# Reordering the last layernorm-1 pair turns inside the peeled first FFN tile, on the tensor, scalar and vector engines

A Trainium2 kernel in raw Bass, reviewed for correctness before it was run.

## The reference

~~~python
import numpy as np
import jax
import jax.numpy as jnp
def _softmax(x, axis=-1):
    return jax.nn.softmax(x, axis=axis)
def _gelu(x):
    return jax.nn.gelu(x, approximate=True)
def _silu(x):
    return jax.nn.silu(x)
def _sigmoid(x):
    return jax.nn.sigmoid(x)
def _layernorm(x, axis=-1, eps=1e-05):
    m = jnp.mean(x, axis=axis, keepdims=True)
    v = jnp.var(x, axis=axis, keepdims=True)
    return (x - m) / jnp.sqrt(v + eps)
def _scatter_add(tgt, idx, src, axis=0):
    return tgt.at[idx].add(src)
def _segment_sum(src, seg, n):
    return jax.ops.segment_sum(src, seg, n)
kernel_name = 'mk_seq_postln_d1_jaxref_r8_68060a'
def setup_inputs(seed: int=0):
    np.random.seed(seed)
    _w = jnp.asarray
    def _L0_attn_setup():
        import math
        import jax, jax.numpy as jnp
        import numpy as np
        D, DK, DV = (128, 128, 128)
        B, S = (4, 256)
        key = jax.random.key(seed)
        ks = jax.random.split(key, 4)
        std_qk = math.sqrt(2.0 / (D + DK))
        std_v = math.sqrt(2.0 / (D + DV))
        return {'X': jax.random.normal(ks[0], (B, S, D), dtype=jnp.float32), 'W_q': jax.random.normal(ks[1], (D, DK), dtype=jnp.float32) * std_qk, 'W_k': jax.random.normal(ks[2], (D, DK), dtype=jnp.float32) * std_qk, 'W_v': jax.random.normal(ks[3], (D, DV), dtype=jnp.float32) * std_v, 'b_q': jnp.zeros((DK,), dtype=jnp.float32), 'b_k': jnp.zeros((DK,), dtype=jnp.float32), 'b_v': jnp.zeros((DV,), dtype=jnp.float32)}
    _L0_attn_in = _L0_attn_setup()
    def _L0_ffn_setup():
        import jax, jax.numpy as jnp
        import numpy as np
        D_IN, D_HID = (128, 512)
        def _ternary(key, shape):
            return jax.random.randint(key, shape, -1, 2).astype(jnp.float32)
        def _tlin(x, w, s):
            return jnp.einsum('bsi,oi->bso', x, w) * s
        key = jax.random.key(seed)
        ks = jax.random.split(key, 12)
        inv = lambda fan: 1.0 / np.sqrt(fan).astype(np.float32)
        return {'x': jax.random.normal(ks[0], (4, 256, D_IN), dtype=jnp.float32), 'w1_w': _ternary(ks[1], (D_HID, D_IN)), 'w1_s': jax.random.uniform(ks[2], (D_HID,), dtype=jnp.float32) * inv(D_IN), 'w2_w': _ternary(ks[3], (D_HID, D_IN)), 'w2_s': jax.random.uniform(ks[4], (D_HID,), dtype=jnp.float32) * inv(D_IN), 'h1_w': _ternary(ks[5], (D_HID, D_HID)), 'h1_s': jax.random.uniform(ks[6], (D_HID,), dtype=jnp.float32) * inv(D_HID), 'h2_w': _ternary(ks[7], (D_HID, D_HID)), 'h2_s': jax.random.uniform(ks[8], (D_HID,), dtype=jnp.float32) * inv(D_HID), 'w3_w': _ternary(ks[9], (D_IN, D_HID)), 'w3_s': jax.random.uniform(ks[10], (D_IN,), dtype=jnp.float32) * inv(D_HID)}
    _L0_ffn_in = _L0_ffn_setup()
    _d = {'L0_attn_X': _L0_attn_in['X'], 'L0_attn_W_q': _L0_attn_in['W_q'], 'L0_attn_W_k': _L0_attn_in['W_k'], 'L0_attn_W_v': _L0_attn_in['W_v'], 'L0_attn_b_q': _L0_attn_in['b_q'], 'L0_attn_b_k': _L0_attn_in['b_k'], 'L0_attn_b_v': _L0_attn_in['b_v'], 'L0_ffn_w1_w': _L0_ffn_in['w1_w'], 'L0_ffn_w1_s': _L0_ffn_in['w1_s'], 'L0_ffn_w2_w': _L0_ffn_in['w2_w'], 'L0_ffn_w2_s': _L0_ffn_in['w2_s'], 'L0_ffn_h1_w': _L0_ffn_in['h1_w'], 'L0_ffn_h1_s': _L0_ffn_in['h1_s'], 'L0_ffn_h2_w': _L0_ffn_in['h2_w'], 'L0_ffn_h2_s': _L0_ffn_in['h2_s'], 'L0_ffn_w3_w': _L0_ffn_in['w3_w'], 'L0_ffn_w3_s': _L0_ffn_in['w3_s']}
    _x0 = _d['L0_attn_X']
    _d['L0_attn_X'] = jax.random.normal(jax.random.fold_in(jax.random.key(seed), 1), (2, 1024, 128), dtype=_x0.dtype)
    del _x0
    return _d
def reference(L0_attn_X, L0_attn_W_q, L0_attn_W_k, L0_attn_W_v, L0_attn_b_q, L0_attn_b_k, L0_attn_b_v, L0_ffn_w1_w, L0_ffn_w1_s, L0_ffn_w2_w, L0_ffn_w2_s, L0_ffn_h1_w, L0_ffn_h1_s, L0_ffn_h2_w, L0_ffn_h2_s, L0_ffn_w3_w, L0_ffn_w3_s):
    def _L0_attn_ref(X, W_q, W_k, W_v, b_q, b_k, b_v):
        import math
        import jax, jax.numpy as jnp
        import numpy as np
        D, DK, DV = (128, 128, 128)
        B, S = (4, 256)
        scale = 1.0 / math.sqrt(DK)
        Q = X @ W_q + b_q
        K = X @ W_k + b_k
        V = X @ W_v + b_v
        A = jnp.einsum('bsd,btd->bst', Q, K) * scale
        A = jax.nn.softmax(A, axis=2)
        return jnp.einsum('bst,btv->bsv', A, V)
    def _L0_ffn_ref(x, w1_w, w1_s, w2_w, w2_s, h1_w, h1_s, h2_w, h2_s, w3_w, w3_s):
        import jax, jax.numpy as jnp
        import numpy as np
        D_IN, D_HID = (128, 512)
        def _ternary(key, shape):
            return jax.random.randint(key, shape, -1, 2).astype(jnp.float32)
        def _tlin(x, w, s):
            return jnp.einsum('bsi,oi->bso', x, w) * s
        h = jax.nn.silu(_tlin(x, w1_w, w1_s)) * _tlin(x, w2_w, w2_s)
        h = jax.nn.gelu(_tlin(h, h1_w, h1_s), approximate=False)
        h = jax.nn.gelu(_tlin(h, h2_w, h2_s), approximate=False)
        return _tlin(h, w3_w, w3_s)
    x = L0_attn_X
    x = _layernorm(x + _L0_attn_ref(x, L0_attn_W_q, L0_attn_W_k, L0_attn_W_v, L0_attn_b_q, L0_attn_b_k, L0_attn_b_v), axis=-1)
    x = _layernorm(x + _L0_ffn_ref(x, L0_ffn_w1_w, L0_ffn_w1_s, L0_ffn_w2_w, L0_ffn_w2_s, L0_ffn_h1_w, L0_ffn_h1_s, L0_ffn_h2_w, L0_ffn_h2_s, L0_ffn_w3_w, L0_ffn_w3_s), axis=-1)
    return x
_drawn_inputs = setup_inputs
def setup_inputs(seed=0):
    import zlib
    import numpy as np
    out = dict(_drawn_inputs(seed))
    spreads = {'L0_attn_b_q': (0.0, 0.8), 'L0_attn_b_k': (0.0, 0.8), 'L0_attn_b_v': (0.0, 0.1)}
    factors = {'L0_ffn_w1_w': 8.0,
     'L0_ffn_w1_s': 8.0,
     'L0_ffn_w2_w': 8.0,
     'L0_ffn_w2_s': 8.0,
     'L0_ffn_h1_w': 8.0,
     'L0_ffn_h1_s': 8.0,
     'L0_ffn_h2_w': 8.0,
     'L0_ffn_h2_s': 8.0,
     'L0_ffn_w3_w': 8.0,
     'L0_ffn_w3_s': 8.0}
    for name, (base, spread) in spreads.items():
        noise = np.random.default_rng([zlib.crc32(name.encode()), seed]).standard_normal(out[name].shape)
        drawn = base * np.exp(spread * noise) if base else spread * noise
        out[name] = jnp.asarray(drawn.astype(out[name].dtype))
    for name, factor in factors.items():
        out[name] = (out[name] * factor).astype(out[name].dtype)
    return out
~~~

## The kernel before

This version passed the check below.

Parts that the change does not touch are left out, as marked.

~~~python
from contextlib import ExitStack
import concourse.bass as bass
from concourse import mybir
F32 = mybir.dt.float32
F32R = mybir.dt.float32r
ALU = mybir.AluOpType
ACT = mybir.ActivationFunctionType
AX = mybir.AxisListType
P = 128
B, S, D = 2, 1024, 128
HID = 512
TILE = 512
NT = B * S // TILE
STEPS = B * S // P
PAIRS = STEPS // 2
KB = S // P
HC = HID // P
SCALE = D ** -0.5
EPS = 1e-5
W1, W2, W3, H1, H2 = 0, 1, 2, 3, 3 + HC
WCH = H2 + HC
RAW_SLOTS = 4
BUFS = 2
BQ, BK, S1, S2, HS1, HS2, S3 = 0, 1, 2, 2 + HC, 2 + 2 * HC, 2 + 3 * HC, 2 + 4 * HC
VECS = S3 + 1
def build(nc, xT, x, wqkv, bv, vecs, wffn, eye, out):
    with ExitStack() as ctx:
        def sb(name, shape, dt):
            return ctx.enter_context(nc.sbuf_tensor(name, shape, dt))
        def ps(name, shape):
            return ctx.enter_context(nc.psum_tensor(name, shape, F32))
        def sem(name):
            return ctx.enter_context(nc.semaphore(name))
# ... lines 34 to 99 left out
        HALF = TILE // 2
        y_end, yn_end = [bank[6], bank[0]], [bank[7], bank[1]]
        x1T_ps = [bank[3] if p in (PAIRS - 3, PAIRS - 2) else misc_ps for p in range(PAIRS)]
        WARM_UPS = 7
# ... lines 104 to 154 left out
        def _(pe):
            pe.sem_inc(h2_done, 1)
            pe.sem_inc(y_done, 1)
            pe.sem_inc(yn_done, 1)
            def split_product(dst, lhs, rhs, first, last):
                (ar, al), (br, bl) = lhs, rhs
                nc.tensor.matmul(dst, ar, br, start=first, stop=False)
                nc.tensor.matmul(dst, ar, bl, start=False, stop=False)
                return nc.tensor.matmul(dst, al, br, start=False, stop=last)
# ... lines 164 to 221 left out
            def turn_back(p):
# ... lines 223 to 231 left out
                last.then_inc(back_done, 1)
            def turn_x1(p):
                pe.wait_ge(x1_ok, p + 1)
                if x1T_ps[p] is misc_ps:
# ... lines 236 to 266 left out
            def attention_step(s):
# ... lines 268 to 273 left out
                if s >= 2:
                    weigh_values((s - 2) // 2, s % 2)
                if s >= 7 and s % 2 == 1:
                    turn_x1((s - 7) // 2)
            for s in range(2, STEPS - 3):
                attention_step(s)
            pe.wait_ge(exp_ok, STEPS - 2)
            pe.wait_ge(low_sum_ok, WCH)
            pe.wait_ge(consts_ok, 3)
            nc.tensor.matmul(bank[2][0:1, 0:WCH], ones[:], low_sum[:], start=True, stop=True).then_inc(low_all, 1)
            turn_probs(STEPS - 3)
            pe.wait_ge(low_flag_ok, 1)
            has_low = pe.value_load(low_flag[0:1, 0:1], min_val=0, max_val=2**31 - 1)
            def rest(low):
                def ffn_product(dst, lhs, rhs, first, last):
                    (ar, al), (br, bl) = lhs, rhs
                    nc.tensor.matmul(dst, ar, br, start=first, stop=False)
                    if low:
                        nc.tensor.matmul(dst, al, br, start=False, stop=False)
                    return nc.tensor.matmul(dst, ar, bl, start=False, stop=last)
                def gated(t, c):
                    feats = slice(P * c, P * (c + 1))
                    cols = bass.ts(t, TILE)
                    pe.wait_ge(u_ok, HC * t + c + BUFS)
                    ffn_product(gate_ps, (wf_r[:, W1, feats], wf_l[:, W1, feats]),
                                (xt_r[:, cols], xt_l[:, cols]), True, True).then_inc(gate_done, 1)
                    pe.wait_ge(h0_ok, HC * t + c + 1)
                    ffn_product(up_ps, (wf_r[:, W2, feats], wf_l[:, W2, feats]),
                                (xt_r[:, cols], xt_l[:, cols]), True, True).then_inc(up_done, 1)
                def hidden1(t, c):
                    pe.wait_ge(h1f_ok, HC * t + c + 1)
                    for k in range(HC):
                        if c == 0:
                            pe.wait_ge(h0l_dve if k % 2 else h0l_pool, 2 * t + k // 2 + 2)
                        last = ffn_product(h1_ps[c % 2], (wf_r[:, H1 + k, P * c:P * (c + 1)], wf_l[:, H1 + k, P * c:P * (c + 1)]),
                                           (h0_r[:, k, :], h0_l[:, k, :]), k == 0, k == HC - 1)
                    last.then_inc(h1_done, 1)
                def hidden2(t, c):
                    pe.wait_ge(h2f_ok, HC * t + c + 1)
                    for k in range(HC):
                        if c == 0:
                            pe.wait_ge(h1l_ok, HC * t + k + 1 + BUFS)
                        last = ffn_product(h2_ps[c % 2], (wf_r[:, H2 + k, P * c:P * (c + 1)], wf_l[:, H2 + k, P * c:P * (c + 1)]),
                                           (h1_r[:, k, :], h1_l[:, k, :]), k == 0, k == HC - 1)
                    last.then_inc(h2_done, 1)
                def project(t):
                    pe.wait_ge(yT_ok, t + 1)
                    for k in range(HC):
                        pe.wait_ge(h2l_ok, HC * t + k + 1 + BUFS)
                        last = ffn_product(y_ps, (wf_r[:, W3, P * k:P * (k + 1)], wf_l[:, W3, P * k:P * (k + 1)]),
                                           (h2_r[:, k, :], h2_l[:, k, :]), k == 0, k == HC - 1)
                    last.then_inc(y_done, 1)
                def project_half(a, k):
                    half = slice(HALF * a, HALF * (a + 1))
                    return ffn_product(y_end[a][:, 0:HALF], (wf_r[:, W3, P * k:P * (k + 1)], wf_l[:, W3, P * k:P * (k + 1)]),
                                       (h2_r[:, k, half], h2_l[:, k, half]), k == 0, k == HC - 1)
                def turn_y(t):
                    pe.wait_ge(yT_ok, t + 2)
                    pe.wait_ge(z_ok, t + 1)
                    for j in range(4):
                        last = nc.tensor.transpose(yn_ps[:, D * j:D * (j + 1)], yT[:, P * j:P * (j + 1)], ident[:])
                    last.then_inc(yn_done, 1)
                pe.wait_ge(x1Tl_ok, 2)
                scores(STEPS - 1)
                turn_x1(PAIRS - 5)
                weigh_values(PAIRS - 3, 1)
                pe.wait_ge(exp_ok, STEPS - 1)
                gated(0, 0)
                turn_probs(STEPS - 2)
                turn_back(PAIRS - 3)
                weigh_values(PAIRS - 2, 0)
                gated(0, 1)
                turn_probs(STEPS - 1)
                weigh_values(PAIRS - 2, 1)
                gated(0, 2)
                turn_x1(PAIRS - 4)
                weigh_values(PAIRS - 1, 0)
                gated(0, 3)
                turn_back(PAIRS - 2)
                weigh_values(PAIRS - 1, 1)
                gated(1, 0)
                hidden1(0, 0)
                def tile(t, first=False, last=False):
                    if first:
                        turn_back(PAIRS - 1)
                        turn_x1(PAIRS - 3)
                    elif not last:
                        gated(t + 1, 0)
                    if not first and not last:
                        project(t - 1)
                    hidden1(t, 1)
                    if first:
                        turn_x1(PAIRS - 2)
                    elif not last:
                        turn_y(t - 1)
                    if not last:
                        gated(t + 1, 1)
                    hidden1(t, 2)
                    hidden1(t, 3)
                    if last:
                        project(t - 1)
                    if not last:
                        gated(t + 1, 2)
                    if first:
                        turn_x1(PAIRS - 1)
                    hidden2(t, 0)
                    if first:
                        pe.wait_ge(x1Tl_ok, PAIRS - 1)
                    hidden2(t, 1)
                    if not last:
                        gated(t + 1, 3)
                    if last:
                        turn_y(t - 1)
                    hidden2(t, 2)
                    hidden2(t, 3)
                    if first:
                        pe.wait_ge(x1Tl_ok, PAIRS)
                    if not last:
                        hidden1(t + 1, 0)
                tile(0, first=True)
                with pe.Fori(1, NT - 1) as t:
                    tile(t)
                tile(NT - 1, last=True)
                for a in range(2):
                    if a == 0:
                        pe.wait_ge(yT_ok, NT)
                    for k in range(HC - 1):
                        pe.wait_ge(h2l_ok, HC * (NT - 1) + k + 1 + BUFS)
                        project_half(a, k)
                for a in range(2):
                    pe.wait_ge(h2l_ok, HC * NT + a + BUFS)
                    project_half(a, HC - 1).then_inc(y_done, 1)
                for a in range(2):
                    pe.wait_ge(yT_ok, NT + 1 + a)
                    if a == 0:
                        pe.wait_ge(z_ok, NT)
                    for j in range(2):
                        last = nc.tensor.transpose(yn_end[a][:, D * j:D * (j + 1)], yT[:, HALF * a + P * j:HALF * a + P * (j + 1)], ident[:])
                    last.then_inc(yn_done, 1)
            with pe.If(has_low != 0):
                rest(True)
            with pe.Else():
                rest(False)
        @block.scalar
        def _(act):
            for s in (h1f_ok, h2f_ok):
                act.sem_inc(s, BUFS)
            act.sem_inc(yT_ok, 1)
            def round_xT(t):
                act.wait_ge(xT_in[t], 16)
                nc.scalar.copy(xt_r[:, TILE * t:TILE * (t + 1)], xt32[:, TILE * t:TILE * (t + 1)]).then_inc(xT_r, 1)
            def take_kq(t):
                cols = slice(TILE * t, TILE * (t + 1))
                act.wait_ge(k_done, t + 1)
                nc.scalar.activation(k_r[:, cols], bank[t], ACT.Identity, bias=vec[:, BK:BK + 1]).then_inc(kr_ok, 1)
                act.wait_ge(q_done, t + 1)
                nc.scalar.activation(q32[:, cols], bank[4 + t], ACT.Identity, bias=bqs[:], scale=SCALE).then_inc(q32_ok, 1)
            def soften(s):
                act.wait_ge(max_ok, s + 1)
                if s >= 2:
                    act.wait_ge(pt_done, 2 * s - 2)
                nc.scalar.activation(probs[:, s % 2, :], score[s % 2], ACT.Exp, bias=negmax[:, s:s + 1],
                                     accum_out=rowsum[:, s:s + 1]).then_inc(exp_ok, 1)
            def round_v(t):
                act.wait_ge(v32_ok, t + 1)
                nc.scalar.copy(v_r[:, 4 * t:4 * t + 4, :], xt32[:, TILE * t:TILE * (t + 1)].rearrange("p (n d) -> p n d", d=D)).then_inc(vr_ok, 1)
            def round_probs(s, h):
                p = s // 2
                act.wait_ge(pt_done, 2 * s + h + 1)
                if p >= 2:
                    act.wait_ge(pv_done, p - 1)
                nc.scalar.copy(pt_r[:, p % 2, 4 * h:4 * h + 4, P * (s % 2):P * (s % 2) + P],
                               pt_ps[h].rearrange("p (k q) -> p k q", q=P)).then_inc(ptr_ok, 1)
            def sum_low(n):
                act.wait_ge(wfl_ok, n + 1)
                if n:
                    act.wait_ge(low_sum_ok, n)
                nc.scalar.activation(low_abs[:], wf_l[:, n, :].bitcast(F32), ACT.Abs, scale=2.0 ** 64,
                                     accum_out=low_sum[:, n:n + 1]).then_inc(low_sum_ok, 1)
            def take_oT(p):
                act.wait_ge(pv_done, p + 1)
                if p >= 2:
                    act.wait_ge(back_done, p - 1)
                nc.scalar.copy(oT[:, p % 2, :], pv_ps[:, 0:256]).then_inc(oT_ok, 1)
            def divide(p):
                act.wait_ge(back_done, p + 1)
                act.wait_ge(rinv_ok, p + 1)
                if p >= 2:
                    act.wait_ge(resid_ok, p - 1)
                for u in range(2):
                    last = nc.scalar.activation(attn[:, p % 2, u, :], misc_ps[:, D * u:D * (u + 1)], ACT.Identity,
                                                scale=rinv[:, 2 * p + u:2 * p + u + 1])
                last.then_inc(attn_ok, 1)
            def round_x1(p):
                act.wait_ge(x1T_done, p + 1)
                nc.scalar.copy(xt_r[:, 256 * p:256 * (p + 1)], x1T_ps[p][:, 0:256]).then_inc(x1Tr_ok, 1)
            def tanh_gate(t, c):
                act.wait_ge(gate_done, HC * t + c + 1)
                act.wait_ge(u_ok, HC * t + c + 1)
                nc.scalar.activation(tanh_g[:, c % 2, :], gate_ps, ACT.Tanh, scale=half_s1[:, c:c + 1]).then_inc(tanh_ok, 1)
            def round_h0(t, c):
                act.wait_ge(h0_ok, HC * t + c + 2)
                nc.scalar.copy(h0_r[:, c, :], h0_32[:, c % 2, :]).then_inc(h0r_ok, 1)
            round_xT(0)
            round_xT(1)
            act.wait_ge(small_in, 32)
            act.wait_ge(bqs_ok, 1)
            take_kq(0)
            round_xT(2)
            take_kq(1)
            round_xT(3)
            round_v(0)
            take_kq(2)
            soften(0)
            take_kq(3)
            round_v(1)
            for s in range(STEPS + 2):
                if s >= 4 and s % 2 == 0:
                    take_oT((s - 4) // 2)
                if s == STEPS + 1:
                    round_h0(0, 2)
                    tanh_gate(0, 3)
                if s >= 5 and s % 2 == 1:
                    divide((s - 5) // 2)
                if s == STEPS:
                    tanh_gate(0, 2)
                if s >= 8 and s % 2 == 0:
                    round_x1((s - 8) // 2)
                if s == STEPS - 2:
                    act.wait_ge(half_s_ok, 2)
                    tanh_gate(0, 0)
                if s < STEPS:
                    round_probs(s, 0)
                    round_probs(s, 1)
                if s + 1 < STEPS:
                    soften(s + 1)
                if s < 2:
                    round_v(s + 2)
                if 2 <= s < 2 + WCH:
                    sum_low(s - 2)
                if s == STEPS - 2:
                    tanh_gate(0, 1)
                    round_h0(0, 0)
                if s == STEPS:
                    round_h0(0, 1)
            round_h0(0, 3)
            take_oT(PAIRS - 1)
            tanh_gate(1, 0)
            nc.scalar.preload_act_table(ACT.Gelu)
            def gelu(t, c, psum, done, value, scale, dst_r, r_ok, f_ok, l_ok, slot):
                act.wait_ge(done, value)
                nc.scalar.activation(dst_r[:, c, :], psum[c % 2], ACT.Gelu, scale=vec[:, scale + c:scale + c + 1]).then_inc(r_ok, 1)
                act.wait_ge(l_ok, HC * t + c + 1)
                nc.scalar.activation(h32[:, slot + c % 2, :], psum[c % 2], ACT.Gelu, scale=vec[:, scale + c:scale + c + 1]).then_inc(f_ok, 1)
            def gelu1(t, c):
                if c == 0:
                    act.wait_ge(h2_done, HC * t + 1)
                gelu(t, c, h1_ps, h1_done, HC * t + c + 1, HS1, h1_r, h1r_ok, h1f_ok, h1l_ok, 0)
            def gelu2(t, c):
                if c == 0:
                    act.wait_ge(y_done, t + 1)
                gelu(t, c, h2_ps, h2_done, HC * t + c + 2, HS2, h2_r, h2r_ok, h2f_ok, h2l_ok, 2)
            def take_y(t):
                act.wait_ge(y_done, t + 2)
                act.wait_ge(yn_done, t + 1)
                nc.scalar.activation(yT, y_ps, ACT.Identity, scale=vec[:, S3:S3 + 1]).then_inc(yT_ok, 1)
            gelu1(0, 0)
            def tile(t, first=False, last=False):
                if first:
                    divide(PAIRS - 1)
                    round_x1(PAIRS - 3)
                elif not last:
                    tanh_gate(t + 1, 0)
                if not first and not last:
                    take_y(t - 1)
                gelu1(t, 1)
                if first:
                    round_x1(PAIRS - 2)
                if not last:
                    tanh_gate(t + 1, 1)
                gelu1(t, 2)
                gelu1(t, 3)
                if not last:
                    round_h0(t + 1, 0)
                    tanh_gate(t + 1, 2)
                    round_h0(t + 1, 1)
                if first:
                    round_x1(PAIRS - 1)
                if last:
                    take_y(t - 1)
                gelu2(t, 0)
                gelu2(t, 1)
                if not last:
                    round_h0(t + 1, 2)
                    tanh_gate(t + 1, 3)
                gelu2(t, 2)
                if not last:
                    round_h0(t + 1, 3)
                if not last:
                    gelu2(t, 3)
                    gelu1(t + 1, 0)
            tile(0, first=True)
            with act.Fori(1, NT - 1) as t:
                tile(t)
            tile(NT - 1, last=True)
            c = HC - 1
            act.wait_ge(h2_done, HC * NT + 1)
            for a in range(2):
                half = slice(HALF * a, HALF * (a + 1))
                nc.scalar.activation(h2_r[:, c, half], h2_ps[c % 2][:, half], ACT.Gelu, scale=vec[:, HS2 + c:HS2 + c + 1]).then_inc(h2r_ok, 1)
                if a == 0:
                    act.wait_ge(h2l_ok, HC * NT)
                nc.scalar.activation(h32[:, 2 + c % 2, half], h2_ps[c % 2][:, half], ACT.Gelu, scale=vec[:, HS2 + c:HS2 + c + 1]).then_inc(h2f_ok, 1)
            for a in range(2):
                act.wait_ge(y_done, NT + 1 + a)
                if a == 0:
                    act.wait_ge(yn_done, NT)
                nc.scalar.activation(yT[:, HALF * a:HALF * (a + 1)], y_end[a][:, 0:HALF], ACT.Identity, scale=vec[:, S3:S3 + 1]).then_inc(yT_ok, 1)
        @block.vector
        def _(dve):
            for s in (u_ok, h1l_ok, h2l_ok):
                dve.sem_inc(s, BUFS)
            for s in (h0_ok, h0l_dve, z_ok):
                dve.sem_inc(s, 1)
            nc.vector.memset(probs[:, 0, 0:P], 0.0).then_inc(warm_ok, 1)
            dve.wait_ge(wqkv_in, 16)
            nc.vector.tensor_copy(w_r, w32[:]).then_inc(wqkv_r, 1)
            dve.wait_ge(wqkv_r, 1)
            nc.vector.tensor_tensor(w_l, w32[:], w_r.bitcast(F32), ALU.subtract).then_inc(wqkv_l, 1)
            def split_xT(t):
                cols = slice(TILE * t, TILE * (t + 1))
                dve.wait_ge(xT_r, t + 1)
                nc.vector.tensor_tensor(xt_l[:, cols], xt32[:, cols], xt_r[:, cols].bitcast(F32), ALU.subtract).then_inc(xT_l, 1)
            def split_k(t):
                cols = slice(TILE * t, TILE * (t + 1))
                dve.wait_ge(kr_ok, t + 1)
                nc.vector.scalar_tensor_tensor(out=k_l[:, cols], in0=bank[t], scalar=vec[:, BK:BK + 1],
                                               in1=k_r[:, cols].bitcast(F32), op0=ALU.add, op1=ALU.subtract).then_inc(kl_ok, 1)
            split_xT(0)
            dve.wait_ge(small_in, 32)
            nc.vector.tensor_scalar(bqs[:], vec[:, BQ:BQ + 1], SCALE, None, ALU.mult).then_inc(bqs_ok, 1)
            nc.vector.tensor_scalar(half_s1[:], vec[:, S1:S1 + HC], 0.5, None, ALU.mult).then_inc(half_s_ok, 1)
            dve.wait_ge(half_s_ok, 1)
            nc.vector.tensor_tensor(half_s1s2[:], half_s1[:], vec[:, S2:S2 + HC], ALU.mult).then_inc(half_s_ok, 1)
            def row_max(s):
                dve.wait_ge(s_done, s + 1)
                nc.vector.tensor_reduce(negmax[:, s:s + 1], score[s % 2], AX.X, ALU.max, negate=True).then_inc(max_ok, 1)
            def bias_v(t):
                dve.wait_ge(v_done, t + 1)
                dst = xt32[:, TILE * t:TILE * (t + 1)].rearrange("p (n d) -> p n d", d=D)
                src = bank[4 + t].rearrange("p (n d) -> p n d", d=D)
                nc.vector.tensor_tensor(dst, src, bvb[:].unsqueeze(1).broadcast_to([P, 4, D]), ALU.add).then_inc(v32_ok, 1)
            def split_probs(s, h):
                p = s // 2
                dve.wait_ge(ptr_ok, 2 * s + h + 1)
                q = slice(P * (s % 2), P * (s % 2) + P)
                nc.vector.tensor_tensor(pt_l[:, p % 2, 4 * h:4 * h + 4, q], pt_ps[h].rearrange("p (k q) -> p k q", q=P),
                                        pt_r[:, p % 2, 4 * h:4 * h + 4, q].bitcast(F32), ALU.subtract).then_inc(ptl_ok, 1)
            def invert_sums(p):
                dve.wait_ge(exp_ok, 2 * p + 2)
                nc.vector.reciprocal(rinv[:, 2 * p:2 * p + 2], rowsum[:, 2 * p:2 * p + 2]).then_inc(rinv_ok, 1)
            def stats1(p):
                dve.wait_ge(resid_ok, p + 1)
                if p:
                    dve.wait_ge(mv1_ok, p)
                for u in range(2):
# ... lines 640 to 643 left out
                last.then_inc(mv1_ok, 1)
            def normalise1(p):
                dve.wait_ge(rstd1_ok, p + 1)
                for s in (2 * p, 2 * p + 1):
                    last = nc.vector.tensor_scalar(xn[:, s, :], xn[:, s, :], mv1[:, s, 0:1], rstd1[:, s:s + 1], ALU.subtract, ALU.mult)
                last.then_inc(x1_ok, 1)
            def split_x1(p):
                dve.wait_ge(x1Tr_ok, p + 1)
                nc.vector.tensor_tensor(xt_l[:, 256 * p:256 * (p + 1)], x1T_ps[p][:, 0:256],
# ... lines 653 to 661 left out
                dve.wait_ge(u_ok, HC * t + c + 1 + BUFS)
                dve.wait_ge(up_done, HC * t + c + 1)
                dve.wait_ge(h0l_dve if c % 2 else h0l_pool, 2 * t + c // 2 + 1)
                nc.vector.scalar_tensor_tensor(out=h0_32[:, c % 2, :], in0=up_ps, scalar=half_s1s2[:, c:c + 1],
                                               in1=u32[:, c % 2, :], op0=ALU.mult, op1=ALU.mult).then_inc(h0_ok, 1)
            def gate(t, c):
                gate_u(t, c)
                gate_h0(t, c)
            def split_h0(t, c):
                dve.wait_ge(h0r_ok, HC * t + c + 1)
                nc.vector.tensor_tensor(h0_l[:, c, :], h0_32[:, c % 2, :], h0_r[:, c, :].bitcast(F32), ALU.subtract).then_inc(h0l_dve, 1)
            split_xT(1)
            split_k(0)
            split_xT(2)
            split_k(1)
            bias_v(0)
            split_xT(3)
            row_max(0)
            split_k(2)
            split_k(3)
            bias_v(1)
            row_max(1)
            for s in range(STEPS + 2):
                if s == STEPS:
                    gate(0, 2)
                if s >= 8 and s % 2 == 0:
                    split_x1((s - 8) // 2)
                if s == STEPS - 2:
                    dve.wait_ge(half_s_ok, 2)
                    gate(0, 0)
                if s == STEPS - 3:
                    dve.wait_ge(low_all, 1)
                    nc.vector.tensor_reduce(low_flag[:].bitcast(F32), bank[2][0:1, 0:WCH], AX.X, ALU.add).then_inc(low_flag_ok, 1)
                if s < STEPS:
                    split_probs(s, 0)
                    split_probs(s, 1)
                if s < 2:
                    bias_v(s + 2)
                if s + 2 < STEPS:
                    row_max(s + 2)
                if s % 2 == 1 and s < STEPS:
                    invert_sums(s // 2)
                if s >= 6 and s % 2 == 0 and s < STEPS:
                    stats1((s - 6) // 2)
                if s < WCH:
                    round_weights(s)
                if s == STEPS - 2:
                    gate(0, 1)
                if s == STEPS:
                    split_h0(0, 1)
                if s == STEPS + 1:
                    gate(0, 3)
                    stats1(PAIRS - 3)
                    split_h0(0, 3)
                    stats1(PAIRS - 2)
            gate(1, 0)
            normalise1(PAIRS - 2)
            def split_h(t, c, f_ok, slot, dst_r, dst_l, l_ok):
                dve.wait_ge(f_ok, HC * t + c + 1 + BUFS)
                nc.vector.tensor_tensor(dst_l[:, c, :], h32[:, slot + c % 2, :], dst_r[:, c, :].bitcast(F32), ALU.subtract).then_inc(l_ok, 1)
            def split_h1(t, c):
                split_h(t, c, h1f_ok, 0, h1_r, h1_l, h1l_ok)
            def split_h2(t, c):
                split_h(t, c, h2f_ok, 2, h2_r, h2_l, h2l_ok)
            def add_residual2(t):
                dve.wait_ge(yn_done, t + 2)
                dve.wait_ge(out_stored, 16 * t + 16)
                nc.vector.tensor_tensor(z, yn_ps.rearrange("p (j d) -> p j d", d=D),
                                        xn[:, bass.ts(t, 4), :], ALU.add).then_inc(z_ok, 1)
            def stats2(t):
                dve.wait_ge(z_ok, t + 2)
                for j in range(4):
                    last = nc.vector.bn_stats(bn6[:, j, :], z[:, j, :])
                dve.drain()
                for j in range(4):
                    last = nc.vector.bn_aggr(mv2[:, j, :], bn6[:, j, :])
                last.then_inc(mv2_ok, 1)
            def normalise2(t):
                dve.wait_ge(rstd2_ok, t + 1)
                for j in range(4):
                    last = nc.vector.tensor_scalar(z[:, j, :], z[:, j, :], mv2[:, j, 0:1], rstd2[:, j:j + 1], ALU.subtract, ALU.mult)
                last.then_inc(out_ok, 1)
            split_h1(0, 0)
            def tile(t, first=False, last=False):
                if first:
                    split_x1(PAIRS - 3)
                    stats1(PAIRS - 1)
                elif not last:
                    gate(t + 1, 0)
                if first:
                    pass
                elif not last:
                    add_residual2(t - 1)
                split_h1(t, 1)
                if first:
                    split_x1(PAIRS - 2)
                if not last:
                    gate(t + 1, 1)
                if first:
                    normalise1(PAIRS - 1)
                elif not last:
                    stats2(t - 1)
                split_h1(t, 2)
                split_h1(t, 3)
                if not last:
                    gate_u(t + 1, 2)
                    split_h0(t + 1, 1)
                    gate_h0(t + 1, 2)
                if first:
                    split_x1(PAIRS - 1)
                elif not last:
                    normalise2(t - 1)
                split_h2(t, 0)
                if last:
                    add_residual2(t - 1)
                split_h2(t, 1)
                if last:
                    stats2(t - 1)
                if not last:
                    gate(t + 1, 3)
                split_h2(t, 2)
                if not last:
                    split_h0(t + 1, 3)
                if not last:
                    split_h2(t, 3)
                if not last:
                    split_h1(t + 1, 0)
            tile(0, first=True)
            with dve.Fori(1, NT - 1) as t:
                tile(t)
            tile(NT - 1, last=True)
            c = HC - 1
            for a in range(2):
                half = slice(HALF * a, HALF * (a + 1))
                dve.wait_ge(h2f_ok, HC * NT + a + BUFS)
                nc.vector.tensor_tensor(h2_l[:, c, half], h32[:, 2 + c % 2, half], h2_r[:, c, half].bitcast(F32), ALU.subtract).then_inc(h2l_ok, 1)
            normalise2(NT - 2)
            for a in range(2):
                two = slice(2 * a, 2 * a + 2)
                dve.wait_ge(yn_done, NT + 1 + a)
                nc.vector.tensor_tensor(z_end[:, two, :], yn_end[a][:, 0:HALF].rearrange("p (j d) -> p j d", d=D),
                                        xn[:, STEPS - 4 + 2 * a:STEPS - 2 + 2 * a, :], ALU.add).then_inc(z_ok, 1)
                dve.wait_ge(z_ok, NT + 1 + a)
                for j in (2 * a, 2 * a + 1):
                    nc.vector.bn_stats(bn6[:, j, :], z_end[:, j, :])
                dve.drain()
                for j in (2 * a, 2 * a + 1):
                    last = nc.vector.bn_aggr(mv2[:, j, :], bn6[:, j, :])
                last.then_inc(mv2_ok, 1)
            for a in range(2):
                dve.wait_ge(rstd2_ok, NT + a)
                for j in (2 * a, 2 * a + 1):
                    last = nc.vector.tensor_scalar(z_end[:, j, :], z_end[:, j, :], mv2[:, j, 0:1], rstd2[:, j:j + 1], ALU.subtract, ALU.mult)
                last.then_inc(out_ok, 1)
        @block.gpsimd
        def _(pool):
            pool.sem_inc(h0l_pool, 1)
            nc.gpsimd.memset(mhalf[:], -0.5).then_inc(consts_ok, 1)
            nc.gpsimd.memset(eps[:], EPS).then_inc(consts_ok, 1)
            nc.gpsimd.memset(ones[:], 1.0).then_inc(consts_ok, 1)
            def split_q(p):
                i, b = p // 2, p % 2
                src = q32[:, S * b + 256 * i:S * b + 256 * (i + 1)]
                if p < 4:
                    pool.wait_ge(q32_ok, 2 * b + i // 2 + 1)
                if p >= 2:
                    pool.wait_ge(s_done, 2 * p - 2)
                nc.gpsimd.tensor_copy(q_r[:, p % 2, :], src).then_inc(qr_ok, 1)
                pool.wait_ge(qr_ok, p + 1)
                nc.gpsimd.tensor_tensor(q_l[:, p % 2, :], src, q_r[:, p % 2, :].bitcast(F32), ALU.subtract).then_inc(ql_ok, 1)
            def split_v(t):
                pool.wait_ge(vr_ok, t + 1)
                src = xt32[:, TILE * t:TILE * (t + 1)].rearrange("p (n d) -> p n d", d=D)
                nc.gpsimd.tensor_tensor(v_l[:, 4 * t:4 * t + 4, :], src, v_r[:, 4 * t:4 * t + 4, :].bitcast(F32), ALU.subtract).then_inc(vl_ok, 1)
            def add_residual(p):
                pool.wait_ge(attn_ok, p + 1)
                if p == 0:
                    pool.wait_ge(x_in, 16)
                nc.gpsimd.tensor_tensor(xn[:, 2 * p:2 * p + 2, :], attn[:, p % 2, :, :], xn[:, 2 * p:2 * p + 2, :], ALU.add).then_inc(resid_ok, 1)
            def normalise1(p):
                two = slice(2 * p, 2 * p + 2)
                pool.wait_ge(mv1_ok, p + 1)
                nc.gpsimd.tensor_scalar(rstd1[:, two], mv1[:, two, 1], EPS, None, ALU.add).then_inc(var1_ok, 1)
                pool.wait_ge(var1_ok, p + 1)
                pool.wait_ge(consts_ok, 3)
# ... lines 847 to 862 left out
            for s in range(STEPS + 2):
# ... lines 864 to 870 left out
                if s >= 6 and s % 2 == 0:
                    normalise1((s - 6) // 2)
                if s < 2:
                    split_v(s + 2)
                if s < WCH:
                    split_weights(s)
                if s == STEPS - 2:
                    split_h0(0, 0)
            normalise1(PAIRS - 2)
            add_residual(PAIRS - 1)
            normalise1(PAIRS - 1)
            def invert_std2(t, rows=slice(0, 4)):
                pool.wait_ge(mv2_ok, t + 1)
                nc.gpsimd.tensor_tensor(rstd2[:, rows], mv2[:, rows, 1], eps[:, rows], ALU.add).then_inc(var2_ok, 1)
                pool.wait_ge(var2_ok, t + 1)
                nc.gpsimd.tensor_tensor(rstd2[:, rows], rstd2[:, rows], mhalf[:, rows], ALU.pow).then_inc(rstd2_ok, 1)
            def tile(t, first=False):
                if not first:
                    invert_std2(t - 1)
                split_h0(t + 1, 0)
                split_h0(t + 1, 2)
            tile(0, first=True)
            with pool.Fori(1, NT - 1) as t:
                tile(t)
# ... lines 895 to 897 left out
def kernel(L0_attn_X, L0_attn_W_q, L0_attn_W_k, L0_attn_W_v, L0_attn_b_q, L0_attn_b_k, L0_attn_b_v,
# ... lines 899 to 922 left out
    args = [nc.dram_tensor(n, arrays[n].shape, mybir.dt.from_np(arrays[n].dtype), kind="ExternalInput").ap()
            for n in ("xT", "x", "wqkv", "bv", "vecs", "wffn", "eye")]
    args.append(nc.dram_tensor("out", (P, STEPS, D), F32, kind="ExternalOutput").ap())
# ... lines 926 to 930 left out
~~~

## The change

In the first FFN tile, the transposes of pairs `PAIRS - 3` and `PAIRS - 2` move later, so that `hidden1(0, 1)` and `gated(1, 1)` do not queue behind them on the tensor engine. The scalar engine's `round_x1` and the vector engine's `split_x1` move to the matching places, so all three engines still visit the pairs in the same order. The vector engine's branches for the first and middle tiles are merged where they had become redundant.

~~~diff
--- before.py
+++ after.py
@@ -355,20 +355,21 @@
                 hidden1(0, 0)
                 def tile(t, first=False, last=False):
                     if first:
                         turn_back(PAIRS - 1)
-                        turn_x1(PAIRS - 3)
                     elif not last:
                         gated(t + 1, 0)
                     if not first and not last:
                         project(t - 1)
                     hidden1(t, 1)
                     if first:
-                        turn_x1(PAIRS - 2)
+                        turn_x1(PAIRS - 3)
                     elif not last:
                         turn_y(t - 1)
                     if not last:
                         gated(t + 1, 1)
+                    if first:
+                        turn_x1(PAIRS - 2)
                     hidden1(t, 2)
                     hidden1(t, 3)
                     if last:
                         project(t - 1)
@@ -540,18 +541,19 @@
             gelu1(0, 0)
             def tile(t, first=False, last=False):
                 if first:
                     divide(PAIRS - 1)
-                    round_x1(PAIRS - 3)
                 elif not last:
                     tanh_gate(t + 1, 0)
                 if not first and not last:
                     take_y(t - 1)
                 gelu1(t, 1)
                 if first:
+                    round_x1(PAIRS - 3)
+                if not last:
+                    tanh_gate(t + 1, 1)
+                if first:
                     round_x1(PAIRS - 2)
-                if not last:
-                    tanh_gate(t + 1, 1)
                 gelu1(t, 2)
                 gelu1(t, 3)
                 if not last:
                     round_h0(t + 1, 0)
@@ -743,23 +745,19 @@
                 last.then_inc(out_ok, 1)
             split_h1(0, 0)
             def tile(t, first=False, last=False):
                 if first:
-                    split_x1(PAIRS - 3)
                     stats1(PAIRS - 1)
                 elif not last:
                     gate(t + 1, 0)
-                if first:
-                    pass
-                elif not last:
                     add_residual2(t - 1)
                 split_h1(t, 1)
                 if first:
-                    split_x1(PAIRS - 2)
+                    split_x1(PAIRS - 3)
                 if not last:
                     gate(t + 1, 1)
                 if first:
-                    normalise1(PAIRS - 1)
+                    split_x1(PAIRS - 2)
                 elif not last:
                     stats2(t - 1)
                 split_h1(t, 2)
                 split_h1(t, 3)
~~~

## The check

The check is the build for the chip, then a run in the instruction-level simulator with its race detector on. The run must end, and the outputs must be finite and agree with the reference within bounds. The ways it can end:

A. it passes
B. a data race: two accesses to the same memory (SBUF, PSUM or DRAM) that nothing orders, a PSUM bank conflict among them
C. a semaphore race: a wait that different increments can meet, or an increment or clear that is not ordered with a wait and can change what the wait sees
D. deadlock or hang: instructions wait on each other for ever, whether the build finds the cycle, the simulator stops, or the run times out
E. NaN or inf turns up in an output or on the way
F. wrong values: finite, but they differ from the reference by more than the check allows
G. a read of memory that was never written or still holds another tile's data, or an access out of bounds
H. the build refuses the kernel: no space, an operand or instruction that the hardware rules do not allow, or a check of the builder such as low-precision accumulation
I. the chip stops the program with an error

## The review, before the run

**Sizes.** `STEPS` = 16, `PAIRS` = 8, `NT` = 4, `HC` = 4. The moved pairs are 5 and 6. Pair 7 stays where it was on all three engines.

**New order in `tile(0, first=True)`**
- PE: `turn_back(7)`, `hidden1(0,1)`, `turn_x1(5)`, `gated(1,1)`, `turn_x1(6)`, `hidden1(0,2)`, `hidden1(0,3)`, `gated(1,2)`, `turn_x1(7)`.
- ACT: `divide(7)`, `gelu1(0,1)`, `round_x1(5)`, `tanh_gate(1,1)`, `round_x1(6)`, and later `round_x1(7)`.
- DVE: `stats1(7)`, `split_h1(0,1)`, `split_x1(5)`, `gate(1,1)`, `split_x1(6)`, and later `split_x1(7)`.

The orders agree, so the moves alone create no cross-engine cycle. `stats1(7)` needs `resid_ok` 8. That comes from Pool's `add_residual(PAIRS - 1)`, ACT's `divide(7)` and PE's `turn_back(7)`, all of which stand early enough.

**PSUM bank 3 (pairs 5 and 6).**
- Both turns write `bank[3]`; `round_x1` and `split_x1` read it.
- The rest of `turn_x1` is not shown. In the old order only `hidden1(0, 1)` stood between the two turns. Its `h1f_ok` wait for 2 is met by the initial `BUFS`, so the old version already needed an explicit wait there, and the change leaves that wait alone.
- `pe.wait_ge(x1Tl_ok, PAIRS - 1)` still precedes `hidden2(t, 1)`, which guards a later use of the bank.

**`xt_r` and `xt_l`.** `gated(1, c)` reads columns 512 to 1023, which are pairs 2 and 3, so moving pairs 5 and 6 does not affect it. `pe.wait_ge(x1Tl_ok, PAIRS)` still stands before the loop that reads pairs 4 to 7.

**Middle and last tiles.** Merging `add_residual2(t - 1)` under `elif not last` keeps the order after `gate(t + 1, 0)`. The last tile takes neither arm, as before. The ACT reshuffle outside `first` changes nothing.

**Least trusted place: the DVE slot after `gate(t + 1, 1)`.** The old line there was `normalise1(PAIRS - 1)`. The new line is `split_x1(PAIRS - 2)`, and the old call reappears nowhere in the diff.

On DVE, `normalise1` subtracts the mean, multiplies by `rstd1` and ends with `last.then_inc(x1_ok, 1)`. DVE called it twice: `normalise1(PAIRS - 2)` before the tile and `normalise1(PAIRS - 1)` inside it. Only the first call remains.

Pool also runs a `normalise1` for every pair, and its tail is not shown. For pairs 6 and 7 it must stop at `rstd1`. If it also normalised pair 7, the earlier version would have normalised that pair twice and counted it twice, yet that version passed. The change does not touch Pool.

**Counting `x1_ok`.** Pool supplies pairs 0 to 5, giving 6. DVE supplies pair 6, giving 7. Nothing supplies the eighth.

`turn_x1` begins with `pe.wait_ge(x1_ok, p + 1)`, so `turn_x1(PAIRS - 1)` waits for 8. Both arms of `pe.If(has_low != 0)` run the same `rest`, so the branch does not matter.

**What follows.**
- PE stops after `gated(1, 2)`.
- ACT stops in `round_x1(7)`, because `x1T_done` stays at 7.
- DVE stops in `split_x1(7)`, waiting for `x1Tr_ok` 8.
- Pool waits in `split_h0(1, 2)` for a rounding that ACT has queued behind `gelu2(0, 1)`.
- No output tile is finished.

This is the unsatisfiable semaphore wait that the Trainium skill ("Debugging Trainium Hangs") lists among the usual causes of a kernel-level hang. The unnormalised rows of pair 7 would give wrong values, but execution never reaches an output. No earlier race shows in the moved work.

Numerics, shapes and dtypes of the moved calls are unchanged.

Chances: A 2%, B 2%, C 1%, D 92%, E 0%, F 2%, G 0%, H 1%, I 0%.

Forecast: D

## The result

The version deadlocked.

~~~text
DeadlockException: Deadlock detected!
simulate(): machine quiescent with 11 timeline(s) still parked — deadlock:
  core 0 I-1614: parked on SemWait { wait: SyncWait { sync_type: semaphore, id: 147, ant_name: Some("x1_ok"), wait_mode: sem_ge_imm, wait_value: Some(8), wait_reg: None }, receive_overhead_ns: 12 }
  core 0 I-2317: parked on SemWait { wait: SyncWait { sync_type: semaphore, id: 148, ant_name: Some("x1T_done"), wait_mode: sem_ge_imm, wait_value: Some(8), wait_reg: None }, receive_overhead_ns: 8 }
  core 0 I-2319: parked on DeviceAcquire { device: Engine { engine: Activation, component: WAIT_STAGE }, role: OTHER, parts: DeviceParts { mask: 65535, mode: 0 } }
  core 0 I-2792: parked on SemWait { wait: SyncWait { sync_type: semaphore, id: 149, ant_name: Some("x1Tr_ok"), wait_mode: sem_ge_imm, wait_value: Some(8), wait_reg: None }, receive_overhead_ns: 7 }
  core 0 I-2794: parked on DeviceAcquire { device: Engine { engine: DVE, component: WAIT_STAGE }, role: OTHER, parts: DeviceParts { mask: 65535, mode: 0 } }
  core 0 I-2796: parked on DeviceAcquire { device: Engine { engine: DVE, component: WAIT_STAGE }, role: OTHER, parts: DeviceParts { mask: 65535, mode: 0 } }
  core 0 I-2798: parked on DeviceAcquire { device: Engine { engine: DVE, component: WAIT_STAGE }, role: OTHER, parts: DeviceParts { mask: 65535, mode: 0 } }
  core 0 I-2801: parked on DeviceAcquire { device: Engine { engine: DVE, component: WAIT_STAGE }, role: OTHER, parts: DeviceParts { mask: 65535, mode: 0 } }
  core 0 I-3140: parked on SemWait { wait: SyncWait { sync_type: semaphore, id: 163, ant_name: Some("h0r_ok"), wait_mode: sem_ge_imm, wait_value: Some(7), wait_reg: None }, receive_overhead_ns: 35 }
  core 0 I-3142: parked on DeviceAcquire { device: Engine { engine: Pool, component: WAIT_STAGE }, role: OTHER, parts: DeviceParts { mask: 65535, mode: 0 } }
  core 0 I-3193: parked on SemWait { wait: SyncWait { sync_type: semaphore, id: 182, ant_name: Some("out_ok"), wait_mode: sem_ge_reg, wait_value: None, wait_reg: Some("SP_tmp_85") }, receive_overhead_ns: 0 }
  The program has branches, so an instruction said to be still to come may never run.
  Core 0: PE is stuck at I-1614 (EventSemaphore, just before kernel.py:240): x1_ok (Sem147) is 7 and must be >= 8. Everything found on this core that adds to it has run; DVE I-2756 (TensorScalarPtr, kernel.py:650) is the last in program order.
[cut]
~~~

## The repair

A later version passed the same check. Against the failing version:

~~~diff
--- before.py
+++ after.py
@@ -750,18 +750,19 @@
                 elif not last:
                     gate(t + 1, 0)
                     add_residual2(t - 1)
                 split_h1(t, 1)
                 if first:
                     split_x1(PAIRS - 3)
                 if not last:
                     gate(t + 1, 1)
                 if first:
+                    normalise1(PAIRS - 1)
                     split_x1(PAIRS - 2)
                 elif not last:
                     stats2(t - 1)
                 split_h1(t, 2)
                 split_h1(t, 3)
                 if not last:
                     gate_u(t + 1, 2)
                     split_h0(t + 1, 1)
                     gate_h0(t + 1, 2)
~~~

## Why

**The fault.** In the vector engine's first tile, the slot after `gate(t + 1, 1)` used to hold `normalise1(PAIRS - 1)`. The change put `split_x1(PAIRS - 2)` there:

```
                 if first:
-                    normalise1(PAIRS - 1)
+                    split_x1(PAIRS - 2)
```

The old `split_x1(PAIRS - 2)` had stood one slot earlier and was only being moved. `normalise1(PAIRS - 1)` was dropped and appears nowhere else in the diff.

**The arithmetic.** `PAIRS` is 8. On DVE, `normalise1` ends with `last.then_inc(x1_ok, 1)`, once per call. DVE had two calls: pair 6 before the tile and pair 7 inside it. After the change only pair 6 remains.

`turn_x1(p)` begins with `pe.wait_ge(x1_ok, p + 1)`, so the turn of pair 7 needs 8. The tool reports "x1_ok (Sem147) is 7 and must be >= 8" and "Everything found on this core that adds to it has run". It names DVE at kernel.py:650 as the last adder. The diff adds a net two lines ahead of that point, so 650 is line 648 of the earlier file: the `tensor_scalar` in DVE's `normalise1`.

**Code order of the stop.**
- PE: `turn_x1(PAIRS - 1)` stands after `gated(1, 2)` and before `hidden2(0, 0)`. It waits for `x1_ok` 8.
- DVE: the increment should have come between `gate(1, 1)` and `split_h1(0, 2)`. DVE passes that place without it and reaches `split_x1(PAIRS - 1)`, before `split_h2(0, 0)`. There it waits for `x1Tr_ok` 8.
- ACT: `round_x1(PAIRS - 1)` stands after `round_h0(1, 1)` and before `gelu2(0, 0)`. It waits for `x1T_done` 8.
- Pool waits for `h0r_ok` 7. Four roundings of tile 0 and two of tile 1 make 6. The seventh, `round_h0(1, 2)`, stands on ACT after the blocked `round_x1`.
- The wait on `out_ok` follows, since no output is finished.

DVE waits for ACT, ACT for PE, and PE for an increment that no remaining instruction makes. This is a missing producer, not a cycle between reordered waits. The other parked lines are instructions held at an engine's `WAIT_STAGE`.

**The repair.** Its one line, `normalise1(PAIRS - 1)` ahead of `split_x1(PAIRS - 2)`, supplies the eighth increment. It also does the missing work: it subtracts the mean from pair 7's rows of `xn` and multiplies them by `rstd1`. So it cures the fault. A bare increment would let PE proceed over unnormalised rows (not run).

The restored call's inputs are ready early enough. It waits for `rstd1_ok` 8 from Pool's `normalise1(PAIRS - 1)`. That needs `mv1_ok` 8 from `stats1(PAIRS - 1)`, which DVE issues earlier in the same tile.

**What has nothing to do with it.** The repair leaves the new places of pairs 5 and 6 on PE, ACT and DVE as they were, and the merged `add_residual2(t - 1)` arm too. The repaired version passes the same check with all of these.

**Not settled.** The tail of Pool's `normalise1` and the body of `turn_x1` are left out. That the seven increments are six from Pool and one from DVE, and that `rstd1_ok` rises in that tail, is therefore inferred; the total of seven is printed. Whether the call would also work after `split_x1(PAIRS - 2)` was not run.

## On a chip

Yes. The code holds no eighth increment of `x1_ok`, so PE would wait for ever and the run would end in a timeout. This rests on the code, on the tool's line that everything found which adds to `x1_ok` has run, and on the Trainium skill page "Debugging Trainium Hangs", which gives unsatisfiable semaphore waits as a cause of kernel hangs; no chip run is shown.

## The review in hindsight

The forecast was right, and so was the cause. The deciding step was treating the DVE edit as a replacement and looking for the old line elsewhere: "the old call reappears nowhere in the diff." The review then counted the semaphore: "Pool supplies pairs 0 to 5, giving 6. DVE supplies pair 6, giving 7. Nothing supplies the eighth." The tool printed the same 7 against 8.

The hidden tail of Pool's `normalise1` was the main place where the count could have been wrong. The review closed it with the earlier version, which passed with DVE normalising pair 7: a second normalisation on Pool should have shown there (inferred, not run).

The predicted stops match as well: `x1T_done` 8 on ACT, `x1Tr_ok` 8 on DVE, and `h0r_ok` 7 on Pool, which is the wait for chunk 2 of tile 1. The review also cleared the deliberate reordering of pairs 5 and 6, and the repaired version passes with that order unchanged. No real flaw shows.

## What to carry to other kernels

When a change moves calls along several engine streams, match every removed line with an added one, and treat a line that is replaced in its slot as removed. For each call left without a match, list the semaphores it increments and recount them against the highest wait, peeled iterations included. When a deadlock report says that everything which adds to a semaphore has run, look for a missing producer before looking for a cycle. Restore the work itself and not only the increment.
